# A change to a kernel

A Trainium2 kernel in raw Bass. Each change is traced through the code before it is run; then its result is given, and at the end why.

## The kernel

This version passes the check below. Parts that the changes do not touch are left out, as marked.

~~~python
from contextlib import ExitStack
import concourse.bass as bass
import numpy as np
from concourse import mybir
ALU = mybir.AluOpType
ACT = mybir.ActivationFunctionType
F32 = mybir.dt.float32
BF16 = mybir.dt.bfloat16
FP16 = mybir.dt.float16
I32 = mybir.dt.int32
AX = mybir.AxisListType
P = 128
B, C, H, W = 8, 64, 16, 16
NB = B // 2
PIX = H * W
COLS = NB * PIX
HC = COLS // 2
TILES = B * PIX // P
# ... lines 19 to 21 left out
E = 8
HD = 8
SCALES = 3
SAMPLES = 36
CG = 16
FH0, FH1, FH3 = 128, 256, 256
CAP = -(-5 * B * PIX // (4 * E))
TOPK = PIX // 2 - 1
# ... lines 30 to 48 stand in the diff
for _n, _s in enumerate(SECTIONS):
    _at = 0
    for _name, _cols in _s:
# ... lines 52 to 58 stand in the diff
        def sem(name):
            return ctx.enter_context(nc.semaphore(name))
        X = sb("X", [P, COLS])
        Y = sb("Y", [P, COLS])
        SQ = sb("SQ", [P, COLS])
        SD = sb("SD", [P, COLS])
        wconst = sb("wconst", [P, WIDTH[0]])
        wbuf = [sb(f"wbuf{i}", [P, max(w for n, w in enumerate(WIDTH) if n and n % 2 == i)]) for i in range(2)]
        wsb = [wconst if n == 0 else wbuf[n % 2] for n in range(len(SECTIONS))]
        PS = ctx.enter_context(nc.psum_tensor("PS", [P, 8 * 512], F32))
        def bank(n, cols=512):
            return PS[:, n * 512:n * 512 + cols]
        def wt(name, a=0, n=None, p0=0, p1=P):
            s, at, cols = AT[name]
            n = cols - a if n is None else n
            return wsb[s][p0:p1, at + a:at + a + n]
# ... lines 75 to 89 stand in the diff
            eng.wait_ge(dve_step, steps["dve"])
        def after_act(eng, ins):
            steps["act"] += 1
            ins.then_inc(act_step, 1)
            eng.wait_ge(act_step, steps["act"])
        def after_pool(eng, ins):
            steps["pool"] += 1
            ins.then_inc(pool_step, 1)
            eng.wait_ge(pool_step, steps["pool"])
        def ln_pe(pe, n):
            for h in range(2):
# ... lines 101 to 121 stand in the diff
            return a.rearrange("p (b r w) -> p b r w", b=2, r=H)
# ... lines 123 to 135 left out
        def tok(t):
            bh, r = t // (2 * NB), t % (2 * NB)
            return slice(C * bh, C * bh + C), slice(r * P, (r + 1) * P)
        with ExitStack() as sctx, nc.Block() as block:
# ... lines 140 to 145 left out
            VKD = sb("VKD", [P, SCALES, NB, 2, P], F32, sctx)
# ... lines 147 to 154 left out
            def _(sp):
                xv = x_dram.rearrange("(g b) c p -> g c b p", g=2)
                for g in range(2):
                    sp.dma_start(X[C * g:C * g + C, :].rearrange("c (b p) -> c b p", b=NB), xv[g]).then_inc(x_in, 16)
                for n in range(3):
                    load_weights(sp, n)
# ... lines 161 to 168 left out
                    pool.tensor_scalar(DG[:, m, :], wt("ident"), wt("dw3", m, 1), None, ALU.mult).then_inc(diag, 1)
# ... lines 170 to 379 left out
        def rank_dve(dve, PR, CMP, CMP2, RANK):
# ... lines 381 to 385 left out
            after(dve, dve.tensor_tensor(CMP2[:, :, :, :], ej, ee, ALU.is_equal))
# ... lines 387 to 422 stand in the diff
                    for i in range(4):
# ... lines 424 to 427 left out
                for q in range(2):
# ... lines 429 to 431 left out
                        mm = pe.transpose(o[0:3 * E, i * P:(i + 1) * P], CW3[:, t, :, :].rearrange("p s e -> p (s e)"), IDB[:, :])
# ... lines 433 to 463 stand in the diff
                ln_act(act, 1, "epst")
# ... lines 465 to 492 stand in the diff
                after(dve, dve.tensor_scalar(RANK[:, :, :], RANK[:, :, :], 2.0, None, ALU.is_lt))
                dve.tensor_tensor(LG[:, :, :], LG[:, :, :], RANK[:, :, :], ALU.mult).then_inc(cw_ready, 1)
# ... lines 495 to 500 left out
# ... lines 501 to 515 stand in the diff
# ... lines 516 to 518 left out
            PY = sb("PY", [P, TILES, 72], F32, sctx)
# ... lines 520 to 522 left out
            WC = sb("WC", [P, SAMPLES, TILES, 4], F32, sctx)
# ... lines 524 to 527 left out
            BC = sb("BC", [P, 2, 2048], FP16, sctx)
            OH = sb("OH", [P, 2, 2, 2048], FP16, sctx)
# ... lines 530 to 538 left out
            def _(sp):
                load_weights(sp, 4)
# ... lines 541 to 543 left out
            def _(pool):
                pool.memset(YP[:, :, :], 0.0).then_inc(y_pad, 1)
                for k in range(3):
                    pool.memset(HS3[k][:, :, :], 0.0).then_inc(h_pad, 1)
                for s in range(SAMPLES):
                    pool.wait_ge(u_ready, s + 1)
                    after_pool(pool, pool.tensor_tensor(V1[:, :, :, :], U[s % 2][:, :, 0:2, :], U[s % 2][:, :, 2:4, :], ALU.add))
                    if s >= 16 and s % 8 == 0:
                        pool.wait_ge(vt_ps, 4 * (s // 8 - 1))
                    pool.tensor_tensor(VAL[:, (s // 8) % 2, :, s % 8, :], V1[:, :, 0, :], V1[:, :, 1, :], ALU.add).then_inc(val_ready, 1)
                    steps["pool"] += 0
                    pool.wait_ge(val_ready, s + 1)
            @block.tensor
            def _(pe):
# ... lines 558 to 640 left out
                for bp in range(2):
# ... lines 642 to 650 stand in the diff
                ln_act(act, 2, "epsc")
                act.wait_ge(w_in[3], 16)
# ... lines 653 to 687 left out
            def _(dve):
# ... lines 689 to 694 left out
                dve.tensor_copy(IDH[:, :], wt("ident"))
# ... lines 696 to 735 left out
                        ins = dve.tensor_scalar(OH[:, s % 2, qh, :], BC[:, s % 2, :], wt("qidx", qh, 1), None, ALU.is_equal)
                    ins.then_inc(oh_ready, 1)
                def weigh(s):
# ... lines 739 to 741 left out
                    for half in range(2):
# ... lines 743 to 745 left out
                        ins = dve.tensor_tensor(o, src, w, ALU.mult)
                    ins.then_inc(u_ready, 1)
# ... lines 748 to 752 left out
                for bp in range(2):
# ... lines 754 to 761 stand in the diff
            JUNK = sb("JUNK", [P, 2, TILES, PIX], F32, sctx)
# ... lines 763 to 772 stand in the diff
            @block.tensor
            def _(pe):
# ... lines 775 to 784 stand in the diff
                    pe.matmul(bank(q), wt("ones"), DIAG[:, 4 * q:4 * q + 4, :], start=True, stop=True).then_inc(row_ps, 1)
                pe.wait_ge(dg2_ready, 1)
# ... lines 787 to 809 stand in the diff
                act.wait_ge(w_in[4], 16)
                for bp in range(2):
                    act.wait_ge(wm_ps, bp + 1)
# ... lines 813 to 828 stand in the diff
                    if t % 4 == 3:
                        ins.then_inc(dg_ready, 1)
                for t in range(TILES):
# ... lines 832 to 834 left out
                    ins = dve.scalar_tensor_tensor(out=JUNK[:, 1, t, :], in0=row, scalar=WCOL[:, t:t + 1],
# ... lines 836 to 841 left out
                for t in range(TILES):
                    ins = dve.tensor_scalar(DIAG2[:, t, :], wt("ident"), WSEL[:, t:t + 1], None, ALU.mult)
                ins.then_inc(dg2_ready, 1)
                after(dve, dve.tensor_tensor(X[:, :], X[:, :], Y[:, :], ALU.add))
                for bp in range(2):
                    c = slice(bp * HC, (bp + 1) * HC)
                    dve.wait_ge(hid_used, 4 * bp + 4)
                    dve.wait_ge(wm_in, bp + 1)
# ... lines 850 to 857 stand in the diff
            gbank = [4, 5, 6, 7, 0, 1, 2, 3]
            @block.sync
            def _(sp):
                load_weights(sp, 6)
            @block.tensor
            def _(pe):
                ln_pe(pe, 4)
                pe.wait_ge(ln_done, 10)
                pe.wait_ge(w_in[5], 16)
                for k in range(4):
                    for h in range(2):
                        pe.matmul(bank(gbank[2 * k + h]), wt("ssw", k * P, P), Y[:, h * HC:(h + 1) * HC],
                                  start=True, stop=True).then_inc(gate_ps, 1)
            @block.scalar
            def _(act):
                ln_act(act, 4, "epsc")
                act.wait_ge(w_in[5], 16)
                for k in range(4):
                    for h in range(2):
                        act.wait_ge(gate_ps, 2 * k + h + 1)
                        act.activation(GATES[k][:, h * HC:(h + 1) * HC], bank(gbank[2 * k + h]), ACT.Sigmoid,
                                       bias=wt("ssb", k, 1)).then_inc(gate_in, 1)
            @block.vector
            def _(dve):
# ... lines 882 to 889 left out
                dve.tensor_tensor(DG_[:, :], DG_[:, :], Y[:, :], ALU.mult)
# ... lines 891 to 898 stand in the diff
            WT = sb("WT", [E, PIX], F32, sctx)
# ... lines 900 to 902 left out
            BNT = [sb(f"BNT{i}", [P, E], F32, sctx) for i in range(2)]
# ... lines 904 to 912 left out
            def _(sp):
                load_weights(sp, 7)
# ... lines 915 to 988 left out
            def _(dve):
# ... lines 990 to 993 left out
                dve.tensor_copy(SEL2[:, :, :], wt("ident", 0, E, 0, E).rearrange("p (e o) -> p e o", o=1).broadcast_to([E, E, P]))
# ... lines 995 to 1010 left out
                for n in range(NU):
# ... lines 1012 to 1015 left out
                    dve.tensor_tensor(H2W[:, n % 2, :].rearrange("p (b n) -> p b n", b=2),
                                      H2[:, n % 2, :].rearrange("p (b n) -> p b n", b=2), w, ALU.mult).then_inc(weighted, 1)
                for h in range(2):
# ... lines 1019 to 1026 stand in the diff
            M = sb("M7", [P, 2, HC], F32, sctx)
            ACC = sb("ACC7", [P, COLS], F32, sctx)
            y_pad, pads, diag, ones_set, z_ps, z_in, r_ps, r_in, k_ps, k_used, o_ready, o_ps = (sem("s7_" + n) for n in (
# ... lines 1030 to 1033 left out
            def _(sp):
                load_weights(sp, 8)
            @block.gpsimd
            def _(pool):
                pool.memset(YP[:, :, :], 0.0).then_inc(y_pad, 1)
                for b in (ZP, OP):
                    pool.memset(b[:, :, :], 0.0).then_inc(pads, 1)
                pool.wait_ge(w_in[7], 16)
                for i, name in enumerate(("dwi", "dwo")):
                    for m in range(9):
                        pool.tensor_scalar(DGI[:, 9 * i + m, :], wt("ident"), wt(name, m, 1), None, ALU.mult).then_inc(diag, 1)
# ... lines 1045 to 1071 left out
            def _(act):
                ln_act(act, 6, "epsc")
                act.wait_ge(w_in[7], 16)
                act.wait_ge(pads, 1)
                for h in range(2):
                    act.wait_ge(z_ps, h + 1)
                    act.activation(pair(ZP, h, 2, 2), images(bank(4 + h)), ACT.Identity, bias=wt("dbi")).then_inc(z_in, 1)
                for h in range(2):
                    act.wait_ge(r_ps, h + 1)
                    act.activation(R[0:32, h * HC:(h + 1) * HC], bank(6 + h)[0:32, :], ACT.Relu, bias=wt("bred", 0, 1, 0, 32)).then_inc(r_in, 1)
            @block.vector
            def _(dve):
# ... lines 1084 to 1089 left out
                for n in range(18):
# ... lines 1091 to 1094 left out
                    dve.tensor_tensor(images(o), images(bank(n % 4)), pair(ZP, h, 1 + k // 3, 1 + k % 3), ALU.mult).then_inc(k_used, 1)
# ... lines 1096 to 1100 left out
                for h in range(2):
# ... lines 1102 to 1109 stand in the diff
            CMP2 = sb("CMP28", [P, TILES, E, E], F32, sctx)
            RANK = sb("RANK8", [P, TILES, E], F32, sctx)
            OH8 = sb("OH8", [P, TILES, E], F32, sctx)
# ... lines 1113 to 1120 stand in the diff
            MASK = sb("MASK8", [P, HC], I32, sctx)
            (g_ps, g_exp, g_sum, oh_ready, cum_ps, nm_ready, t_ps, t_in, yu_in, scale_ready, sc_ps, sc_in, hid_ps, hid_in_a, hid_in_v,
# ... lines 1123 to 1139 stand in the diff
                pe.matmul(bank(6, P), wt("tri"), oh, start=True, stop=True)
                pe.matmul(bank(7, P), wt("ones"), oh, start=True, stop=True).then_inc(cum_ps, 1)
                for k in range(2):
# ... lines 1143 to 1145 left out
                    for q in range(4):
                        for i in range(4):
                            mm = pe.transpose(bank(q)[0:E, i * P:(i + 1) * P], (OH8, RANK)[k][:, 4 * q + i, :], wt("ident"))
                        mm.then_inc(t_ps, 1)
# ... lines 1150 to 1186 stand in the diff
                act.activation(LG[:, :, :], LG[:, :, :], ACT.Exp).then_inc(g_sum, 1)
# ... lines 1188 to 1197 stand in the diff
                    act.activation(HID[:, n % 4, :], bank(2 + n % 4), ACT.Relu, bias=wt("b1_3", 2 * e + m, 1)).then_inc(hid_in_a, 1)
                for bp in range(2):
                    act.wait_ge(sc_ps, bp + 1)
                    act.activation(SCB[:, bp * HC:(bp + 1) * HC], bank(6 + bp), ACT.Copy).then_inc(sc_in, 1)
            @block.vector
            def _(dve):
                ln_dve(dve, 7, flat)
                dve.wait_ge(w_in[8], 16)
# ... lines 1206 to 1212 stand in the diff
                dve.tensor_scalar(OH8[:, :, :], RANK[:, :, :], 1.0, None, ALU.is_lt).then_inc(oh_ready, 1)
# ... lines 1214 to 1228 left out
                after(dve, dve.tensor_tensor(GATE[:, 0, :], GATE[:, 0, :], GATE[:, 1, :], ALU.mult))
                for t in range(TILES):
# ... lines 1231 to 1237 stand in the diff
                    dve.tensor_scalar(HID[:, n % 4, :], bank(2 + n % 4), wt("b1_3", 2 * e + m, 1), 0.0, ALU.add, ALU.max).then_inc(hid_in_v, 1)
# ... lines 1239 to 1252 left out
                    after(dve, dve.tensor_tensor(X[:, c], X[:, c], FIN[:, 1, :], ALU.add))
# ... lines 1254 to 1261 stand in the diff
                sp.wait_ge(stored, 32)
def pack_weights(v):
    packs = [np.zeros((P, w), np.float32) for w in WIDTH]
    def put(name, a, p0=0, at=0):
        a = np.asarray(a)
        a = a.reshape(a.shape[0], -1)
        s, c0, cols = AT[name]
        assert at + a.shape[1] <= cols, name
        packs[s][p0:p0 + a.shape[0], c0 + at:c0 + at + a.shape[1]] = a
    def twice(name, a, at=0):
        a = np.asarray(a)
        put(name, a.reshape(a.shape[0], -1), 0, at)
        put(name, a.reshape(a.shape[0], -1), 64, at)
    def diag2(name, a, at=0, width=None):
        width = width or a.shape[1]
        put(name, a, 0, at)
# ... lines 1278 to 1291 stand in the diff
    put("epsb", np.full((P, 1), 1e-3, f))
    ch = [np.array([g * 24 + j * HD + e for g in range(8) for e in range(HD)]) for j in range(3)]
# ... lines 1294 to 1302 left out
    for s, (w, b) in enumerate((("qkv_w", "qkv_b"), ("pw3_w", "pw3_b"), ("pw5_w", "pw5_b"))):
# ... lines 1304 to 1309 left out
        for j in range(3):
# ... lines 1311 to 1316 left out
            twice("pwkv", np.concatenate([m[1], m[2]], 1), ((s - 1) * 3 + j) * P)
    for s in range(SCALES):
# ... lines 1319 to 1332 stand in the diff
    for m in range(9):
# ... lines 1334 to 1339 left out
    for h in range(2):
        py = (pix // W + h * H // 2)[:, None] + (tap // 3 - 1)[None]
        px = (pix % W)[:, None] + (tap % 3 - 1)[None]
        put("pos", np.concatenate([py, px], 1).astype(f), 0, h * 72)
# ... lines 1344 to 1361 stand in the diff
    twice("wr2", v["L2_ffn_Wr"])
# ... lines 1363 to 1376 left out
    for k in range(9):
        a = np.broadcast_to(v["L3_conv_w_span"][k][:, None], (16, C))
        put("span", a, 0, k * P)
        put("span", a, 16, k * P + C)
# ... lines 1381 to 1387 stand in the diff
    for e in range(E):
# ... lines 1389 to 1400 stand in the diff
    nc = bacc.Bacc("TRN2", target_bir_lowering=False, num_devices=1)
    arrays = {"x_dram": np.ascontiguousarray(v["x"]).reshape(B, C, PIX)}
    x_dram = nc.dram_tensor("x_dram", (B, C, PIX), F32, kind="ExternalInput").ap()
    packs = []
    for n, a in enumerate(pack_weights(v)):
# ... lines 1406 to 1411 stand in the diff
~~~

## The check

Each version is built for the chip and then run in the instruction-level simulator with its race detector on. The run must end, and the outputs must be finite and agree with the reference within bounds. A version can fail by a data race, a semaphore race, a deadlock, NaN or inf, wrong values, a read of memory that it has not written, or a refusal by the build. The simulator fills memory that was never written with NaN and refuses most reads of bytes that still belong to an earlier tile.

## Change 1, to the kernel above

~~~diff
--- before.py
+++ after.py
@@ -30,19 +30,19 @@
 GSCALE = 4096.0
 BIG = 1.0e30
 SECTIONS = [
-    [("center", P), ("mean", P), ("ident", P), ("ones", P), ("half", 192), ("before", E * E), ("epsc", 1), ("epst", 1), ("epsa", 1), ("epsb", 1)],
+    [("center", P), ("mean32", 32), ("spread", 4 * P), ("ident", P), ("ones", P), ("before", E * E), ("epsc", 1), ("epst", 1), ("epsa", 1), ("epsb", 1)],
     [("wq3", 3 * P), ("bq3", 3), ("wkv", P), ("bkv", SCALES * P), ("dw5", 75), ("db5", 3), ("dw3", 27), ("db3", 3),
      ("pwq", 6 * P), ("bqq", 3), ("pwkv", 6 * P), ("proj", 3 * P), ("bproj", 1), ("vkmask", P)],
-    [("gate0", E), ("gb0", E), ("w1_0", E * FH0), ("b1_0", E), ("w2_0", E * 192), ("b2_0", 192),
+    [("gate0", 2 * E), ("gb0", E), ("w1_0", E * 2 * FH0), ("b1_0", E), ("w2_0", E * C), ("b2_0", C),
      ("sel24", E)],
     [("c1w", 9 * P), ("c1b", 1), ("c2w", 9 * 72), ("c2b", 72), ("pos", 2 * 72),
-     ("qidx", 2), ("wd", 5 * 192)],
-    [("wr1", 1), ("br1", 1), ("before1", 2 * PIX), ("w1_1", FH1), ("b1_1", 2), ("w2_1", 2 * 192), ("b2_1", 1)],
+     ("qidx", 2), ("wd", 5 * C)],
+    [("wr1", 2), ("br1", 1), ("before1", 2 * PIX), ("w1_1", 2 * FH1), ("b1_1", 2), ("w2_1", 2 * C), ("b2_1", 1)],
     [("ssw", 4 * P), ("ssb", 4)],
     [("wr2", E), ("br2", E), ("w1_2", E * P), ("w2_2", E * P), ("wo_2", E * P), ("bn1", 5 * E),
      ("bn2", 5 * E), ("bo2", P)],
     [("dwi", 9), ("dbi", 1), ("red", 32), ("bred", 1), ("span", 9 * P), ("dwo", 9), ("dbo", 1)],
-    [("gate3", E), ("gb3", E), ("tri", P), ("w1_3", E * FH3), ("b1_3", E * 2), ("w2_3", E * 2 * 192), ("b2_3", 192)],
+    [("gate3", 2 * E), ("gb3", E), ("tri", P), ("w1_3", E * FH3), ("b1_3", E * 2), ("w2_3", E * 2 * C), ("b2_3", C)],
 ]
 AT = {}
 WIDTH = []
@@ -52,7 +52,7 @@
         AT[_name] = (_n, _at, _cols)
         _at += _cols
     WIDTH.append(_at)
-def build(nc, x_dram, packs, out_dram, stages=8):
+def build(nc, x_dram, packs, out_dram):
     with ExitStack() as ctx:
         def sb(name, shape, dt=F32, where=None):
             return (where or ctx).enter_context(nc.sbuf_tensor(name, shape, dt))
@@ -75,15 +75,14 @@
         x_in = sem("x_in")
         w_in = [sem(f"w_in{n}") for n in range(len(SECTIONS))]
         stored = sem("stored")
-        ln_centered, ln_squared, ln_var, ln_sd, ln_done = (sem(n) for n in (
-            "ln_centered", "ln_squared", "ln_var", "ln_sd", "ln_done"))
+        ln_centered, ln_squared, ln_var, ln_sd, ln_rstd, ln_spread, ln_placed, ln_done = (sem(n) for n in (
+            "ln_centered", "ln_squared", "ln_var", "ln_sd", "ln_rstd", "ln_spread", "ln_placed", "ln_done"))
         dve_step = sem("dve_step")
         act_step = sem("act_step")
         pool_step = sem("pool_step")
         steps = {"dve": 0, "act": 0, "pool": 0}
         def load_weights(sp, n):
-            if n < len(SECTIONS) and n <= stages:
-                sp.dma_start(wsb[n][:, 0:WIDTH[n]], packs[n]).then_inc(w_in[n], 16)
+            sp.dma_start(wsb[n][:, 0:WIDTH[n]], packs[n]).then_inc(w_in[n], 16)
         def after(eng, ins):
             steps["dve"] += 1
             ins.then_inc(dve_step, 1)
@@ -101,21 +100,37 @@
                 pe.matmul(bank(h), wt("center"), X[:, h * HC:(h + 1) * HC], start=True, stop=True).then_inc(ln_centered, 1)
             for h in range(2):
                 pe.wait_ge(ln_squared, 2 * n + h + 1)
-                pe.matmul(bank(2 + h), wt("mean"), SQ[:, h * HC:(h + 1) * HC], start=True, stop=True).then_inc(ln_var, 1)
+                for q in range(4):
+                    mm = pe.matmul(bank(2 + h, P)[32 * q:32 * q + 32, :], wt("mean32"), SQ[:, h * HC + q * P:h * HC + (q + 1) * P],
+                                   start=True, stop=True, tile_position=(0, 32 * q))
+                mm.then_inc(ln_var, 1)
+            for h in range(2):
+                pe.wait_ge(ln_rstd, 2 * n + h + 1)
+                for q in range(4):
+                    mm = pe.matmul(bank(2 + h)[:, q * P:(q + 1) * P], wt("spread", q * P, P), SD[:, h * P:(h + 1) * P],
+                                   start=True, stop=True)
+                mm.then_inc(ln_spread, 1)
         def ln_act(act, n, eps):
             for h in range(2):
                 act.wait_ge(ln_centered, 2 * n + h + 1)
                 act.activation(SQ[:, h * HC:(h + 1) * HC], bank(h), ACT.Square).then_inc(ln_squared, 1)
             for h in range(2):
                 act.wait_ge(ln_var, 2 * n + h + 1)
-                act.activation(SD[:, h * HC:(h + 1) * HC], bank(2 + h), ACT.Sqrt, bias=wt(eps)).then_inc(ln_sd, 1)
+                act.activation(SD[:, h * P:(h + 1) * P], bank(2 + h, P), ACT.Sqrt, bias=wt(eps)).then_inc(ln_sd, 1)
         def ln_dve(dve, n, out_of):
             for h in range(2):
-                c = slice(h * HC, (h + 1) * HC)
+                o, view = out_of(h)
+                dve.wait_ge(ln_centered, 2 * n + h + 1)
+                dve.tensor_copy(o, view(bank(h))).then_inc(ln_placed, 1)
+            for h in range(2):
+                c = slice(h * P, (h + 1) * P)
                 dve.wait_ge(ln_sd, 2 * n + h + 1)
-                after(dve, dve.reciprocal(SD[:, c], SD[:, c]))
+                dve.reciprocal(SD[:, c], SD[:, c]).then_inc(ln_rstd, 1)
+            for h in range(2):
                 o, view = out_of(h)
-                dve.tensor_tensor(o, view(bank(h)), view(SD[:, c]), ALU.mult).then_inc(ln_done, 1)
+                dve.wait_ge(ln_placed, 2 * n + h + 1)
+                dve.wait_ge(ln_spread, 2 * n + h + 1)
+                dve.tensor_tensor(o, o, view(bank(2 + h)), ALU.mult).then_inc(ln_done, 1)
         def flat(h):
             return Y[:, h * HC:(h + 1) * HC], lambda a: a
         def images(a):
@@ -387,36 +402,38 @@
             after(dve, dve.tensor_tensor(CMP2[:, :, :, :], CMP2[:, :, :, :], low, ALU.mult))
             after(dve, dve.tensor_tensor(CMP[:, :, :, :], CMP[:, :, :, :], CMP2[:, :, :, :], ALU.add))
             after(dve, dve.tensor_reduce(RANK[:, :, :], CMP[:, :, :, :], AX.X, ALU.add))
-        if stages >= 2:
-          with ExitStack() as sctx, nc.Block() as block:
+        with ExitStack() as sctx, nc.Block() as block:
             LG = sb("LG", [P, TILES, E], F32, sctx)
             RED = sb("RED", [P, TILES], F32, sctx)
             CMP = sb("CMP", [P, TILES, E, E], F32, sctx)
             CMP2 = sb("CMP2", [P, TILES, E, E], F32, sctx)
             RANK = sb("RANK", [P, TILES, E], F32, sctx)
             CW3 = sb("CW3", [P, TILES, 3, E], BF16, sctx)
-            CWT = sb("CWT", [E, TILES * P], F32, sctx)
-            CWT3 = sb("CWT3", [3 * E, TILES * P], BF16, sctx)
-            SELB = sb("SELB", [3 * E, E * P], BF16, sctx)
+            CWT = sb("CWT", [P, TILES * P], F32, sctx)
+            CWT3 = sb("CWT3", [P, TILES * P], BF16, sctx)
+            SELB = sb("SELB", [P, E * P], BF16, sctx)
             IDB = sb("IDB", [P, P], BF16, sctx)
             HID = sb("HID", [P, 2, HC], F32, sctx)
-            HS = sb("HS", [P, 2, HC], F32, sctx)
+            HS = sb("HS", [P, 4, HC], F32, sctx)
             g_ps, g_exp, g_sum, cw_ready, cwt_ps, cwt_in, hid_ps, hid_in, bc_ps, hs_ready, hs_used, f0_ps, cast0, cwt3_ps = (
                 sem(n) for n in ("g_ps", "g_exp", "g_sum", "cw_ready", "cwt_ps", "cwt_in", "hid_ps", "hid_in",
                                  "bc_ps", "hs_ready", "hs_used", "f0_ps", "cast0", "cwt3_ps"))
             CH = 4
+            zeroed = sem("zeroed")
             @block.sync
             def _(sp):
                 load_weights(sp, 3)
+            @block.gpsimd
+            def _(pool):
+                pool.memset(CWT[:, :], 0.0).then_inc(zeroed, 1)
+                pool.memset(CWT3[:, :], 0.0).then_inc(zeroed, 1)
             @block.tensor
             def _(pe):
                 ln_pe(pe, 1)
                 pe.wait_ge(ln_done, 4)
                 pe.wait_ge(w_in[2], 16)
-                for t in range(TILES):
-                    pp, cc = tok(t)
-                    mm = pe.matmul(bank(4 + t // 8)[:, (t % 8) * E:(t % 8 + 1) * E], Y[pp, cc],
-                                   wt("gate0", 0, E, pp.start, pp.stop), start=True, stop=True)
+                for r in range(TILES // 2):
+                    mm = pe.matmul(bank(4)[:, r * 2 * E:(r + 1) * 2 * E], Y[:, r * P:(r + 1) * P], wt("gate0"), start=True, stop=True)
                 mm.then_inc(g_ps, 1)
                 pe.wait_ge(cw_ready, 1)
                 for q in range(4):
@@ -433,31 +450,31 @@
                     mm.then_inc(cwt3_ps, 1)
                 pe.wait_ge(cwt_in, 6)
                 def up(n):
-                    e, c = n // CH, n % CH
-                    bh, bp = c // 2, c % 2
-                    pp = slice(C * bh, C * bh + C)
-                    if n >= 2:
-                        pe.wait_ge(hid_in, n - 1)
-                        pe.wait_ge(hs_ready, n - 1)
-                    pe.matmul(bank(2 + n % 2), wt("w1_0", e * FH0, FH0, pp.start, pp.stop), Y[pp, bp * HC:(bp + 1) * HC],
+                    e, bp, bh = n // CH, (n // 2) % 2, n % 2
+                    if n >= 3:
+                        pe.wait_ge(hid_in, n - 2)
+                        pe.wait_ge(hs_ready, n - 2)
+                    pe.matmul(bank(2 + n % 3), wt("w1_0", (2 * e + bh) * FH0, FH0), Y[:, bp * HC:(bp + 1) * HC],
                               start=True, stop=True).then_inc(hid_ps, 1)
-                    pe.matmul(bank(4 + n % 2), SELB[:, e * P:(e + 1) * P], CWT3[:, c * HC:(c + 1) * HC],
+                    pe.matmul(bank(5 + n % 3), SELB[:, e * P:(e + 1) * P], CWT3[:, (2 * bh + bp) * HC:(2 * bh + bp + 1) * HC],
                               start=True, stop=True).then_inc(bc_ps, 1)
                 def down(n):
-                    e, c = n // CH, n % CH
-                    bh, bp = c // 2, c % 2
-                    pe.wait_ge(hs_ready, n + 1)
-                    pe.matmul(bank(bp), wt("w2_0", e * 192 + (C if bh == 0 else 0), P), HS[:, n % 2, :],
-                              start=(e == 0 and bh == 0), stop=False).then_inc(hs_used, 1)
+                    e, bp = n // CH, (n // 2) % 2
+                    for bh in range(2):
+                        pe.wait_ge(hs_ready, n + bh + 1)
+                        pe.matmul(bank(bp)[C * bh:C * bh + C, :], wt("w2_0", e * C, C), HS[:, (n + bh) % 4, :],
+                                  start=(e == 0), stop=False).then_inc(hs_used, 1)
                 up(0)
-                for n in range(E * CH):
-                    if n + 1 < E * CH:
-                        up(n + 1)
+                up(1)
+                for n in range(0, E * CH, 2):
+                    if n + 2 < E * CH:
+                        up(n + 2)
+                        up(n + 3)
                     down(n)
                 for bp in range(2):
                     for bh in range(2):
-                        mm = pe.matmul(bank(bp), wt("b2_0", C if bh == 0 else 0, P, 0, E), CWT[:, (2 * bh + bp) * HC:(2 * bh + bp + 1) * HC],
-                                       start=False, stop=(bh == 1))
+                        mm = pe.matmul(bank(bp)[C * bh:C * bh + C, :], wt("b2_0"), CWT[:, (2 * bh + bp) * HC:(2 * bh + bp + 1) * HC],
+                                       start=False, stop=True)
                     mm.then_inc(f0_ps, 1)
             @block.scalar
             def _(act):
@@ -465,28 +482,30 @@
                 act.wait_ge(w_in[2], 16)
                 act.wait_ge(g_exp, 1)
                 act.activation(LG[:, :, :], LG[:, :, :], ACT.Exp).then_inc(g_sum, 1)
+                act.wait_ge(zeroed, 2)
                 for q in range(4):
                     act.wait_ge(cwt_ps, q + 1)
-                    act.activation(CWT[:, q * HC:(q + 1) * HC], bank(q)[0:E, :], ACT.Copy).then_inc(cwt_in, 1)
+                    act.activation(CWT[0:E, q * HC:(q + 1) * HC], bank(q)[0:E, :], ACT.Copy).then_inc(cwt_in, 1)
                 for q in range(2):
                     act.wait_ge(cwt3_ps, q + 1)
-                    act.activation(CWT3[:, q * 1024:(q + 1) * 1024], bank(4 + q).bitcast(BF16)[0:3 * E, :], ACT.Copy).then_inc(cwt_in, 1)
+                    act.activation(CWT3[0:3 * E, q * 1024:(q + 1) * 1024], bank(4 + q).bitcast(BF16)[0:3 * E, :], ACT.Copy).then_inc(cwt_in, 1)
                 for n in range(E * CH):
                     act.wait_ge(hid_ps, n + 1)
                     if n >= 2:
                         act.wait_ge(hs_ready, n - 1)
-                    act.activation(HID[:, n % 2, :], bank(2 + n % 2), ACT.Gelu, bias=wt("b1_0", n // CH, 1)).then_inc(hid_in, 1)
+                    act.activation(HID[:, n % 2, :], bank(2 + n % 3), ACT.Gelu, bias=wt("b1_0", n // CH, 1)).then_inc(hid_in, 1)
             @block.vector
             def _(dve):
                 ln_dve(dve, 1, flat)
                 dve.wait_ge(w_in[2], 16)
-                sel = wt("sel24", 0, E, 0, 3 * E).rearrange("p (e o) -> p e o", o=1).broadcast_to([3 * E, E, P])
+                sel = wt("sel24").rearrange("p (e o) -> p e o", o=1).broadcast_to([P, E, P])
                 dve.tensor_copy(SELB[:, :].rearrange("p (e m) -> p e m", e=E), sel).then_inc(cast0, 1)
                 dve.tensor_copy(IDB[:, :], wt("ident"))
                 dve.wait_ge(g_ps, 1)
                 for bh in range(2):
                     gb = wt("gb0").rearrange("p (o e) -> p o e", o=1).broadcast_to([P, 8, E])
-                    ins = dve.tensor_tensor(LG[:, 8 * bh:8 * bh + 8, :], bank(4 + bh, 8 * E).rearrange("p (t e) -> p t e", e=E), gb, ALU.add)
+                    raw = bank(4, TILES * E).rearrange("p (r h e) -> p h r e", h=2, e=E)
+                    ins = dve.tensor_tensor(LG[:, 8 * bh:8 * bh + 8, :], raw[:, bh], gb, ALU.add)
                 after(dve, ins)
                 softmax_dve(dve, LG, RED, TILES, g_exp, 1, g_sum)
                 rank_dve(dve, LG, CMP, CMP2, RANK)
@@ -501,15 +520,14 @@
                 for n in range(E * CH):
                     dve.wait_ge(hid_in, n + 1)
                     dve.wait_ge(bc_ps, n + 1)
-                    if n >= 2:
-                        dve.wait_ge(hs_used, n - 1)
-                    dve.tensor_tensor(HS[:, n % 2, :], bank(4 + n % 2), HID[:, n % 2, :], ALU.mult).then_inc(hs_ready, 1)
+                    if n >= 4:
+                        dve.wait_ge(hs_used, n - 3)
+                    dve.tensor_tensor(HS[:, n % 4, :], bank(5 + n % 3), HID[:, n % 2, :], ALU.mult).then_inc(hs_ready, 1)
                 for bp in range(2):
                     c = slice(bp * HC, (bp + 1) * HC)
                     dve.wait_ge(f0_ps, bp + 1)
                     dve.tensor_tensor(X[:, c], bank(bp), X[:, c], ALU.add)
-        if stages >= 3:
-          with ExitStack() as sctx, nc.Block() as block:
+        with ExitStack() as sctx, nc.Block() as block:
             VTA = sb("VTA", [P, 5, TILES * P], F32, sctx)
             front = VTA[:, :, :].rearrange("p n c -> p (n c)")
             YP = front[:, 0:PROWS * PW].rearrange("p (r w) -> p r w", w=PW)
@@ -642,9 +660,9 @@
                     for ch in range(5):
                         rows = P if ch < 4 else 64
                         for bh in range(2):
-                            mm = pe.matmul(bank(2 + bp), wt("wd", ch * 192 + (C if bh == 0 else 0), P, 0, rows),
+                            mm = pe.matmul(bank(2 + bp)[C * bh:C * bh + C, :], wt("wd", ch * C, C, 0, rows),
                                            VTA[0:rows, ch, (2 * bh + bp) * HC:(2 * bh + bp + 1) * HC],
-                                           start=(ch == 0 and bh == 0), stop=(ch == 4 and bh == 1))
+                                           start=(ch == 0), stop=(ch == 4))
                     mm.then_inc(dc_ps, 1)
             @block.scalar
             def _(act):
@@ -754,8 +772,7 @@
                     c = slice(bp * HC, (bp + 1) * HC)
                     dve.wait_ge(dc_ps, bp + 1)
                     dve.scalar_tensor_tensor(out=X[:, c], in0=bank(2 + bp), scalar=0.0, in1=X[:, c], op0=ALU.max, op1=ALU.add)
-        if stages >= 4:
-          with ExitStack() as sctx, nc.Block() as block:
+        with ExitStack() as sctx, nc.Block() as block:
             WCOL = sb("WCOL", [P, TILES], F32, sctx)
             WSEL = sb("WSEL", [P, TILES], F32, sctx)
             CNT = sb("CNT", [P, 2, TILES], F32, sctx)
@@ -763,10 +780,10 @@
             DIAG = sb("DIAG", [P, TILES, P], F32, sctx)
             DIAG2 = sb("DIAG2", [P, TILES, P], F32, sctx)
             WMB = sb("WMB", [P, COLS], F32, sctx)
-            HID = sb("HID1", [P, 2, HC], F32, sctx)
+            HID = sb("HID1", [P, 4, HC], F32, sctx)
             w_ps, dg_ready, row_ps, dg2_ready, wm_ps, wm_in, hid_ps, hid_in, hid_used, f_ps = (sem("s4_" + n) for n in (
                 "w_ps", "dg_ready", "row_ps", "dg2_ready", "wm_ps", "wm_in", "hid_ps", "hid_in", "hid_used", "f_ps"))
-            UNITS = [(bh, bp, m) for bp in range(2) for bh in range(2) for m in range(2)]
+            UNITS = [(bh, bp, m) for bp in range(2) for m in range(2) for bh in range(2)]
             @block.sync
             def _(sp):
                 load_weights(sp, 5)
@@ -775,10 +792,8 @@
                 ln_pe(pe, 3)
                 pe.wait_ge(ln_done, 8)
                 pe.wait_ge(w_in[4], 16)
-                for t in range(TILES):
-                    pp, cc = tok(t)
-                    mm = pe.matmul(bank(4 + t // 8)[:, t % 8:t % 8 + 1], Y[pp, cc], wt("wr1", 0, 1, pp.start, pp.stop),
-                                   start=True, stop=True)
+                for r in range(TILES // 2):
+                    mm = pe.matmul(bank(4)[:, r * 2:(r + 1) * 2], Y[:, r * P:(r + 1) * P], wt("wr1"), start=True, stop=True)
                 mm.then_inc(w_ps, 1)
                 for q in range(4):
                     pe.wait_ge(dg_ready, q + 1)
@@ -787,23 +802,26 @@
                 for bp in range(2):
                     for bh in range(2):
                         q = 2 * bh + bp
-                        mm = pe.matmul(bank(6 + bp), wt("half", C if bh == 0 else 0, P), DIAG2[:, 4 * q:4 * q + 4, :],
-                                       start=(bh == 0), stop=(bh == 1))
+                        mm = pe.matmul(bank(6 + bp)[C * bh:C * bh + C, :], wt("ones", 0, C), DIAG2[:, 4 * q:4 * q + 4, :],
+                                       start=True, stop=True)
                     mm.then_inc(wm_ps, 1)
                 def up(n):
                     bh, bp, m = UNITS[n]
                     if n >= 2:
                         pe.wait_ge(hid_in, n - 1)
-                    pe.matmul(bank(2 + n % 2), wt("w1_1", m * P, P, C * bh, C * bh + C),
-                              Y[C * bh:C * bh + C, bp * HC:(bp + 1) * HC], start=True, stop=True).then_inc(hid_ps, 1)
+                    pe.matmul(bank(2 + n % 2), wt("w1_1", bh * FH1 + m * P, P),
+                              Y[:, bp * HC:(bp + 1) * HC], start=True, stop=True).then_inc(hid_ps, 1)
                 up(0)
-                for n, (bh, bp, m) in enumerate(UNITS):
-                    if n + 1 < len(UNITS):
-                        up(n + 1)
-                    pe.wait_ge(hid_in, n + 1)
-                    mm = pe.matmul(bank(bp), wt("w2_1", m * 192 + (C if bh == 0 else 0), P), HID[:, n % 2, :],
-                                   start=(bh == 0 and m == 0), stop=(bh == 1 and m == 1))
-                    mm.then_inc(hid_used, 1)
+                up(1)
+                for n in range(0, len(UNITS), 2):
+                    if n + 2 < len(UNITS):
+                        up(n + 2)
+                        up(n + 3)
+                    for i in range(2):
+                        bh, bp, m = UNITS[n + i]
+                        pe.wait_ge(hid_in, n + i + 1)
+                        pe.matmul(bank(bp)[C * bh:C * bh + C, :], wt("w2_1", m * C, C), HID[:, (n + i) % 4, :],
+                                  start=(m == 0), stop=(m == 1)).then_inc(hid_used, 1)
             @block.scalar
             def _(act):
                 ln_act(act, 3, "epst")
@@ -813,16 +831,17 @@
                     act.activation(WMB[:, bp * HC:(bp + 1) * HC], bank(6 + bp), ACT.Copy).then_inc(wm_in, 1)
                 for n, (bh, bp, m) in enumerate(UNITS):
                     act.wait_ge(hid_ps, n + 1)
-                    if n >= 2:
-                        act.wait_ge(hid_used, n - 1)
-                    act.activation(HID[:, n % 2, :], bank(2 + n % 2), ACT.Gelu_apprx_tanh, bias=wt("b1_1", m, 1)).then_inc(hid_in, 1)
+                    if n >= 4:
+                        act.wait_ge(hid_used, n - 3)
+                    act.activation(HID[:, n % 4, :], bank(2 + n % 2), ACT.Gelu_apprx_tanh, bias=wt("b1_1", m, 1)).then_inc(hid_in, 1)
             @block.vector
             def _(dve):
                 ln_dve(dve, 3, flat)
                 dve.wait_ge(w_in[4], 16)
                 dve.wait_ge(w_ps, 1)
                 for bh in range(2):
-                    ins = dve.tensor_scalar(WCOL[:, 8 * bh:8 * bh + 8], bank(4 + bh, 8), wt("br1"), None, ALU.add)
+                    raw = bank(4, TILES).rearrange("p (r h) -> p h r", h=2)
+                    ins = dve.tensor_scalar(WCOL[:, 8 * bh:8 * bh + 8], raw[:, bh], wt("br1"), None, ALU.add)
                 after(dve, ins)
                 for t in range(TILES):
                     ins = dve.tensor_scalar(DIAG[:, t, :], wt("ident"), WCOL[:, t:t + 1], None, ALU.mult)
@@ -850,8 +869,7 @@
                     after(dve, dve.scalar_tensor_tensor(out=SQ[:, c], in0=bank(bp), scalar=wt("b2_1"), in1=WMB[:, c],
                                                         op0=ALU.add, op1=ALU.mult))
                     dve.tensor_tensor(X[:, c], X[:, c], SQ[:, c], ALU.add)
-        if stages >= 5:
-          with ExitStack() as sctx, nc.Block() as block:
+        with ExitStack() as sctx, nc.Block() as block:
             GATES = [sb(f"GATE{k}", [P, COLS], F32, sctx) for k in range(4)]
             ST = sb("ST", [P, COLS], F32, sctx)
             gate_ps, gate_in = sem("s5_gate_ps"), sem("s5_gate_in")
@@ -891,8 +909,7 @@
                 after(dve, dve.tensor_tensor(CG_[:, :], CG_[:, :], ST[:, :], ALU.mult))
                 after(dve, dve.tensor_tensor(X[:, :], X[:, :], DG_[:, :], ALU.add))
                 dve.tensor_tensor(X[:, :], X[:, :], CG_[:, :], ALU.add)
-        if stages >= 6:
-          with ExitStack() as sctx, nc.Block() as block:
+        with ExitStack() as sctx, nc.Block() as block:
             SUM = sb("SUM", [P, PIX], F32, sctx)
             LG = sb("LG2", [P, 2, E], F32, sctx)
             RED = sb("RED2", [P, 2], F32, sctx)
@@ -1019,8 +1036,7 @@
                     c = slice(h * HC, (h + 1) * HC)
                     dve.wait_ge(f_ps, h + 1)
                     dve.tensor_tensor(X[:, c], bank(h), X[:, c], ALU.add)
-        if stages >= 7:
-          with ExitStack() as sctx, nc.Block() as block:
+        with ExitStack() as sctx, nc.Block() as block:
             YP, ZP, OP = (sb(n, [P, PROWS, PW], F32, sctx) for n in ("YP7", "ZP7", "OP7"))
             DGI = sb("DGI", [P, 18, P], F32, sctx)
             R = sb("R", [33, COLS], F32, sctx)
@@ -1102,8 +1118,7 @@
                     c = slice(h * HC, (h + 1) * HC)
                     dve.wait_ge(o_ps, h + 1)
                     dve.scalar_tensor_tensor(out=X[:, c], in0=bank(4 + h), scalar=wt("dbo"), in1=X[:, c], op0=ALU.add, op1=ALU.add)
-        if stages >= 8:
-          with ExitStack() as sctx, nc.Block() as block:
+        with ExitStack() as sctx, nc.Block() as block:
             LG = sb("LG8", [P, TILES, E], F32, sctx)
             RED = sb("RED8", [P, TILES], F32, sctx)
             CMP = sb("CMP8", [P, TILES, E, E], F32, sctx)
@@ -1113,8 +1128,8 @@
             TOT = sb("TOT", [P, 3, TILES, E], F32, sctx)
             GATE = sb("GATE8", [P, 2, TILES], F32, sctx)
             DIAG = sb("DIAG8", [P, TILES, P], F32, sctx)
-            YU = sb("YU", [C + E, TILES * P], F32, sctx)
-            OHT = sb("OHT", [E, TILES * P], F32, sctx)
+            YU = sb("YU", [P, TILES * P], F32, sctx)
+            OHT = sb("OHT", [P, TILES * P], F32, sctx)
             SCB = sb("SCB", [P, COLS], F32, sctx)
             HID = sb("HID8", [P, 4, HC], F32, sctx)
             FIN = sb("FIN", [P, 4, HC], F32, sctx)
@@ -1123,17 +1138,20 @@
              hid_used, f_ps) = (sem("s8_" + n) for n in (
                 "g_ps", "g_exp", "g_sum", "oh_ready", "cum_ps", "nm_ready", "t_ps", "t_in", "yu_in", "scale_ready", "sc_ps", "sc_in",
                 "hid_ps", "hid_in_a", "hid_in_v", "hid_used", "f_ps"))
-            UNITS = [(e, m, c) for e in range(E) for c in range(4) for m in range(2)]
+            UNITS = [(e, m, bp, bh) for e in range(E) for bp in range(2) for m in range(2) for bh in range(2)]
             NU = len(UNITS)
+            zeroed = sem("s8_zeroed")
+            @block.gpsimd
+            def _(pool):
+                pool.memset(YU[:, :], 0.0).then_inc(zeroed, 1)
+                pool.memset(OHT[:, :], 0.0).then_inc(zeroed, 1)
             @block.tensor
             def _(pe):
                 ln_pe(pe, 7)
                 pe.wait_ge(ln_done, 16)
                 pe.wait_ge(w_in[8], 16)
-                for t in range(TILES):
-                    pp, cc = tok(t)
-                    mm = pe.matmul(bank(4 + t // 8)[:, (t % 8) * E:(t % 8 + 1) * E], Y[pp, cc],
-                                   wt("gate3", 0, E, pp.start, pp.stop), start=True, stop=True)
+                for r in range(TILES // 2):
+                    mm = pe.matmul(bank(4)[:, r * 2 * E:(r + 1) * 2 * E], Y[:, r * P:(r + 1) * P], wt("gate3"), start=True, stop=True)
                 mm.then_inc(g_ps, 1)
                 pe.wait_ge(oh_ready, 1)
                 oh = OH8[:, :, :].rearrange("p t e -> p (t e)")
@@ -1150,37 +1168,40 @@
                 pe.wait_ge(t_in, 8)
                 pe.wait_ge(yu_in, 2)
                 def up(n):
-                    e, m, c = UNITS[n]
+                    e, m, bp, bh = UNITS[n]
                     if n >= 4:
                         pe.wait_ge((hid_in_a, hid_in_v)[n % 2], n // 2 - 1)
-                    pe.matmul(bank(2 + n % 4), wt("w1_3", e * FH3 + m * P, P, 0, C + E), YU[:, c * HC:(c + 1) * HC],
+                    pe.matmul(bank(2 + n % 4), wt("w1_3", e * FH3 + m * P, P), YU[:, (2 * bh + bp) * HC:(2 * bh + bp + 1) * HC],
                               start=True, stop=True).then_inc(hid_ps, 1)
                 up(0)
                 up(1)
-                for n, (e, m, c) in enumerate(UNITS):
-                    bh, bp = c // 2, c % 2
+                for n in range(0, NU, 2):
                     if n + 2 < NU:
                         up(n + 2)
-                    pe.wait_ge((hid_in_a, hid_in_v)[n % 2], n // 2 + 1)
-                    pe.matmul(bank(bp), wt("w2_3", (2 * e + m) * 192 + (C if bh == 0 else 0), P), HID[:, n % 4, :],
-                              start=(e == 0 and m == 0 and bh == 0), stop=False).then_inc(hid_used, 1)
+                        up(n + 3)
+                    for i, hid_in in enumerate((hid_in_a, hid_in_v)):
+                        e, m, bp, bh = UNITS[n + i]
+                        pe.wait_ge(hid_in, n // 2 + 1)
+                        pe.matmul(bank(bp)[C * bh:C * bh + C, :], wt("w2_3", (2 * e + m) * C, C), HID[:, (n + i) % 4, :],
+                                  start=(e == 0 and m == 0), stop=False).then_inc(hid_used, 1)
                 for bp in range(2):
                     for bh in range(2):
-                        mm = pe.matmul(bank(bp), wt("b2_3", C if bh == 0 else 0, P, 0, E),
-                                       OHT[:, (2 * bh + bp) * HC:(2 * bh + bp + 1) * HC], start=False, stop=(bh == 1))
+                        mm = pe.matmul(bank(bp)[C * bh:C * bh + C, :], wt("b2_3"),
+                                       OHT[:, (2 * bh + bp) * HC:(2 * bh + bp + 1) * HC], start=False, stop=True)
                     mm.then_inc(f_ps, 1)
                 pe.wait_ge(scale_ready, 1)
                 for bp in range(2):
                     for bh in range(2):
                         q = 2 * bh + bp
-                        mm = pe.matmul(bank(6 + bp), wt("half", C if bh == 0 else 0, P), DIAG[:, 4 * q:4 * q + 4, :],
-                                       start=(bh == 0), stop=(bh == 1))
+                        mm = pe.matmul(bank(6 + bp)[C * bh:C * bh + C, :], wt("ones", 0, C), DIAG[:, 4 * q:4 * q + 4, :],
+                                       start=True, stop=True)
                     mm.then_inc(sc_ps, 1)
             @block.scalar
             def _(act):
                 ln_act(act, 7, "epst")
                 act.wait_ge(w_in[8], 16)
                 act.wait_ge(ln_done, 16)
+                act.wait_ge(zeroed, 2)
                 for bh in range(2):
                     act.activation(YU[0:C, bh * COLS:(bh + 1) * COLS], Y[C * bh:C * bh + C, :], ACT.Copy).then_inc(yu_in, 1)
                 act.wait_ge(g_exp, 1)
@@ -1188,10 +1209,10 @@
                 for k in range(2):
                     for q in range(4):
                         act.wait_ge(t_ps, 4 * k + q + 1)
-                        o = OHT[:, q * HC:(q + 1) * HC] if k == 0 else YU[C:C + E, q * HC:(q + 1) * HC]
+                        o = OHT[0:E, q * HC:(q + 1) * HC] if k == 0 else YU[C:C + E, q * HC:(q + 1) * HC]
                         act.activation(o, bank(q)[0:E, :], ACT.Copy).then_inc(t_in, 1)
                 for n in range(0, NU, 2):
-                    e, m, c = UNITS[n]
+                    e, m, bp, bh = UNITS[n]
                     act.wait_ge(hid_ps, n + 1)
                     if n >= 4:
                         act.wait_ge(hid_used, n - 3)
@@ -1206,7 +1227,8 @@
                 dve.wait_ge(g_ps, 1)
                 for bh in range(2):
                     gb = wt("gb3").rearrange("p (o e) -> p o e", o=1).broadcast_to([P, 8, E])
-                    ins = dve.tensor_tensor(LG[:, 8 * bh:8 * bh + 8, :], bank(4 + bh, 8 * E).rearrange("p (t e) -> p t e", e=E), gb, ALU.add)
+                    raw = bank(4, TILES * E).rearrange("p (r h e) -> p h r e", h=2, e=E)
+                    ins = dve.tensor_tensor(LG[:, 8 * bh:8 * bh + 8, :], raw[:, bh], gb, ALU.add)
                 after(dve, ins)
                 softmax_dve(dve, LG, RED, TILES, g_exp, 1, g_sum)
                 rank_dve(dve, LG, CMP, CMP2, RANK)
@@ -1231,7 +1253,7 @@
                     ins = dve.tensor_scalar(DIAG[:, t, :], wt("ident"), GATE[:, 0, t:t + 1], None, ALU.mult)
                 ins.then_inc(scale_ready, 1)
                 for n in range(1, NU, 2):
-                    e, m, c = UNITS[n]
+                    e, m, bp, bh = UNITS[n]
                     dve.wait_ge(hid_ps, n + 1)
                     if n >= 4:
                         dve.wait_ge(hid_used, n - 3)
@@ -1254,8 +1276,6 @@
         with nc.Block() as block:
             @block.sync
             def _(sp):
-                for n in range(min(stages, 8) + 1):
-                    sp.wait_ge(w_in[n], 16)
                 ov = out_dram.rearrange("(g b) c p -> g c b p", g=2)
                 for g in range(2):
                     sp.dma_start(ov[g], X[C * g:C * g + C, :].rearrange("c (b p) -> c b p", b=NB)).then_inc(stored, 16)
@@ -1278,14 +1298,15 @@
         put(name, a, 64 if a.shape[0] == 64 else a.shape[0], at + width)
     def rows(name, a, at=0):
         put(name, np.broadcast_to(np.asarray(a).reshape(1, -1), (P, np.asarray(a).size)), 0, at)
-    def middle(name, a, at):
-        put(name, a, 0, at + 64)
     f = np.float32
     eye = np.eye(P, dtype=f)
     blocks = np.kron(np.eye(2, dtype=f), np.ones((C, C), f))
     put("ident", eye)
     put("center", eye - blocks / C)
-    put("mean", blocks / C)
+    put("mean32", np.kron(np.eye(2, dtype=f), np.full((C, 16), 1.0 / C, f)))
+    for q in range(4):
+        for bh in range(2):
+            put("spread", np.ones((1, C), f), 32 * q + 16 * bh, q * P + C * bh)
     put("epsc", np.full((P, 1), 1e-6, f))
     put("epst", np.full((P, 1), 1e-5, f))
     put("epsa", np.full((P, 1), 1e-15, f))
@@ -1319,14 +1340,15 @@
         diag2("proj", v["L0_conv_proj_w"][:, s * C:(s + 1) * C, 0, 0].T, s * P)
     twice("bproj", v["L0_conv_proj_b"][:, None])
     put("vkmask", np.kron(np.eye(16, dtype=f), np.ones((HD, HD), f)))
-    twice("gate0", v["L0_ffn_gate_w"])
+    diag2("gate0", v["L0_ffn_gate_w"])
     rows("gb0", v["L0_ffn_gate_b"])
     rows("before", np.tril(np.ones((E, E), f), -1))
-    twice("w1_0", v["L0_ffn_W1"].transpose(1, 0, 2))
+    for e in range(E):
+        diag2("w1_0", v["L0_ffn_W1"][e], e * 2 * FH0)
     put("b1_0", v["L0_ffn_b1"].T)
     for e in range(E):
-        middle("w2_0", v["L0_ffn_W2"][e], e * 192)
-    middle("b2_0", v["L0_ffn_b2"], 0)
+        put("w2_0", v["L0_ffn_W2"][e], 0, e * C)
+    put("b2_0", v["L0_ffn_b2"])
     put("sel24", np.tile(np.eye(E, dtype=f), (3, 1)))
     c1, c2 = v["L1_conv_w1"], v["L1_conv_w2"]
     order = np.array([(s * 2 + xy) for xy in range(2) for s in range(SAMPLES)])
@@ -1344,18 +1366,17 @@
         put("qidx", (pix + h * P)[:, None].astype(f), 0, h)
     wd = v["L1_conv_wd"].reshape(C, 4, CG, 9).transpose(1, 3, 2, 0).reshape(SAMPLES * CG, C)
     for n in range(5):
-        middle("wd", wd[n * P:(n + 1) * P], n * 192)
-    twice("wr1", v["L1_ffn_wr"])
+        put("wd", wd[n * P:(n + 1) * P], 0, n * C)
+    diag2("wr1", v["L1_ffn_wr"])
     rows("br1", v["L1_ffn_br"])
     for h in range(2):
         put("before1", (np.arange(PIX)[None] < (pix + h * P)[:, None]).astype(f), 0, h * PIX)
-    twice("w1_1", v["L1_ffn_w1"])
+    diag2("w1_1", v["L1_ffn_w1"])
     put("b1_1", v["L1_ffn_b1"].reshape(2, P).T)
     for m in range(2):
-        middle("w2_1", v["L1_ffn_w2"][m * P:(m + 1) * P], m * 192)
+        put("w2_1", v["L1_ffn_w2"][m * P:(m + 1) * P], 0, m * C)
     twice("b2_1", v["L1_ffn_b2"][:, None])
     put("ones", np.ones((P, P), f))
-    put("half", np.ones((P, C), f), 0, C)
     for k in range(4):
         diag2("ssw", v["L2_conv_weight"][k * C:(k + 1) * C].T, k * P)
         twice("ssb", v["L2_conv_bias"][k * C:(k + 1) * C, None], k)
@@ -1381,7 +1402,7 @@
         put("span", np.broadcast_to(v["L3_conv_b_span"][k:k + 1, None], (1, P)), 32, k * P)
     twice("dwo", v["L3_conv_w_out"].reshape(C, 9))
     twice("dbo", v["L3_conv_b_out"][:, None])
-    twice("gate3", v["L3_ffn_gate_w"])
+    diag2("gate3", v["L3_ffn_gate_w"])
     rows("gb3", v["L3_ffn_gate_b"])
     put("tri", np.triu(np.ones((P, P), f)))
     put("w1_3", v["L3_ffn_w1"].transpose(1, 0, 2))
@@ -1389,12 +1410,10 @@
         put("w1_3", np.full((1, FH3), -BIG, f), C + e, e * FH3)
         for m in range(2):
             put("b1_3", v["L3_ffn_b1"][e, m * P:(m + 1) * P, None], 0, 2 * e + m)
-            middle("w2_3", v["L3_ffn_w2"][e, m * P:(m + 1) * P], (2 * e + m) * 192)
-    middle("b2_3", v["L3_ffn_b2"], 0)
+            put("w2_3", v["L3_ffn_w2"][e, m * P:(m + 1) * P], 0, (2 * e + m) * C)
+    put("b2_3", v["L3_ffn_b2"])
     return packs
 def kernel(**inputs):
-    return run(8, **inputs)
-def run(stages, **inputs):
     import concourse.bacc as bacc
     from concourse.bass_utils import run_bass_kernel_spmd
     v = {k: np.asarray(a) for k, a in inputs.items()}
@@ -1406,6 +1425,6 @@
         arrays[f"pack{n}_dram"] = a
         packs.append(nc.dram_tensor(f"pack{n}_dram", a.shape, F32, kind="ExternalInput").ap())
     out = nc.dram_tensor("out_dram", (B, C, PIX), F32, kind="ExternalOutput").ap()
-    build(nc, x_dram, packs, out, stages)
+    build(nc, x_dram, packs, out)
     r = run_bass_kernel_spmd(nc, [arrays], core_ids=[0])
     return r.results[0]["out_dram"].reshape(B, C, H, W)
~~~

### Trace

1. The hunks, in order.
- Sections: `mean` and `half` go; `mean32` and `spread` arrive; gate, up and down weights change width.
- `stages` is dropped, and so are the final `w_in` waits.
- Layer norm: new `ln_rstd`, `ln_spread`, `ln_placed`; variance packed into `bank(2 + h, P)`, rstd spread back over banks 2 and 3; DVE copies banks 0 and 1 early.
- Stage 2: Pool memsets of CWT/CWT3, three-bank rings 2-4 and 5-7, HS with four slots, half-bank outputs.
- Stage 3: `wd` writes half banks.
- Stage 4: `wr1` block diagonal, HID1 with four slots, new UNITS order.
- Stage 8: YU/OHT zeroed, UNITS reordered, half-bank outputs.
- Packing: `diag2` replaces `twice`, `put` replaces `middle`.

2. Packing. `diag2("gate0", ...)` puts [64, 8] at rows 0 and 64, columns 0 and 8; the width is 16. `w1_0` for e=7 starts at 1792 and its lower half ends at 2048, exactly E·2·FH0. `w1_1` has its second block at 256, read as `bh * FH1 + m * P`. `wd` ends at 5·64. `diag2("wr1", ...)` uses `a.shape[1]`, so `L1_ffn_wr` must be two-dimensional; its shape is not printed, though the neighbouring one-dimensional `L1_ffn_b2` is given `[:, None]`. Not decided by the lines shown.

3. Variance values. `mean32` is [128, 32]: columns 0-15 average half 0, columns 16-31 half 1. For q=0 the matmul puts pixels 0-127 of a 512-column half on partitions 0-31; q=3 puts pixels 384-511 on partitions 96-127, `tile_position=(0, 32 * q)`. ACT reads all 128 rows and 128 columns into `SD[:, h * P:(h + 1) * P]`. `spread` for q=3 has ones at row 96 for columns 0-63 and row 112 for columns 64-127, so each output row gets its own half's rstd. All SD rows read are written; no NaN meets a zero weight.

4. Layer norm order on banks 2 and 3. PE waits `ln_rstd` at 2n+h+1; DVE increments it after `ln_sd`, which ACT increments after reading the bank. Spread therefore writes after that read. Each spread matmul has `start=True`; the Trainium skill's PSUM page says this clears bits and not data, so the earlier column groups survive. DVE waits `ln_spread` before reading. The final multiply is ordered behind its copy by `ln_placed`.

5. Banks 0 and 1 in the same layer norm. Which accesses follow `ln_centered`? ACT: `act.wait_ge(ln_centered, 2 * n + h + 1)` then `act.activation(SQ[...], bank(h), ACT.Square)`. DVE: `dve.wait_ge(ln_centered, 2 * n + h + 1)` then `dve.tensor_copy(o, view(bank(h)))`. For n=1, h=0 both wait for value 3, both read all 128 partitions of bank 0, and no line makes either wait for the other. Previously DVE reached `bank(h)` only after `ln_sd`, which followed Square through `ln_squared` and `ln_var`; that chain is gone for the copy. The bytes are only read, so neither value depends on order in plain memory terms. The PSUM page is stricter: ScalarE read with VectorE read on one bank and quadrant raises a collision and returns wrong data. This stays open as an unordered bank conflict, repeated for h=1 and for each shown call.

6. Stage 2 rings. `up(3)` waits `hid_in` 1 and `hs_ready` 1, so unit 0 has left banks 2 and 5. `up(31)` waits 29, freeing unit 28's banks. Loop n=0: up(2), up(3), then down(0) waits `hs_ready` 1 and 2. DVE unit 4 waits `hs_used` 1, which down(0) supplies before up(6). At n=16, up(18) and up(19) wait 16 and 17; unit 16 on DVE needs `hs_used` 13, given by down(12). The last down waits 31 and 32. HID slot n%2 is reused after `hs_ready` n-1. No cycle appears.

7. Stage 2 data. Could rows above 24 be unwritten? Pool zeroes CWT and CWT3, ACT waits `zeroed` 2 before its partial writes, and PE waits `cwt_in` 6. SELB's full rows come from a `sel24` pack that starts as `np.zeros`. Gate logits at `bank(4)` column r·16+h·8+e match `raw[:, bh]`. Bank 4 is reused for transposes only after `cw_ready`.

8. Half-bank accumulation. For bp=0, bh=0 starts on partitions 0-63, then bh=1 starts on 64-127. The PSUM page limits a start's clearing to the written quadrants, so the second start leaves the first group intact. `wd` at ch=4 uses 64 rows on both operands; each half starts at ch=0. Outputs at partitions 0 and 64 are legal column positions.

9. Stage 4. up(2) and up(3) wait `hid_in` 1 and 2; ACT unit 4 waits `hid_used` 1, after down of unit 0. Middle n=4: up(6) waits 5, up(7) waits 6, both reachable with `hid_used` at 4. The last pair waits 7 and 8. The first four units all have bp=0, so DVE's `4 * bp + 4` still names the finished bank. DIAG2 with `wt("ones", 0, C)` supplies both halves.

10. Stage 8. up(4) waits `hid_in_a` 1, up(5) `hid_in_v` 1; ACT unit 4 waits `hid_used` 1. Middle up(32) waits 15 on the ACT counter, which means unit 28 is done. NU is 64; up(63) waits 30, unit 59 done. Start at e=0, m=0 occurs once per bp and bh. YU rows 72-127 are zeroed before ACT's writes, and PE reads after `t_in` 8 and `yu_in` 2. OHT is ordered the same way.

11. Removed waits and space. Every printed stage waits for its own section; the unseen stage heads cannot be checked. wconst grows from 772 to 996 floats, while section 8 falls from 5472 to 3304, so weight space drops overall. HS and HID1 add 4 KiB each to stages holding no printed pressure near the limit. Uses of the removed names in left-out lines cannot be seen.

12. Weighing. Rings, zeroing, weight layout and accumulation agree with the code. The concern that stands is step 5: two engines released by one semaphore onto the same PSUM bank, met first in any layer norm. Whether the detector counts two reads as a conflict is uncertain, which leaves a pass quite possible; on the bank rule stated, a data race by bank conflict is the forecast, with the unseen shape of `L1_ffn_wr` a distant second.

Verdict before the run: it fails with a data race (chance of passing: 50 in 100).

### Result

The version failed with a data race.

~~~text
PsumBankConflict: PSUM bank conflict (core 0): Activation READ(PS) and the earlier DVE READ(PS) both use PSUM bank 0, partitions 0-31, and nothing orders them: the earlier instruction is DVE instruction #1 and engine Activation is only synchronized with DVE instructions through #0.
Prior Instruction I-492 : DVE TensorCopy wait:S[ln_centered]>=1 out=[dt.float32@Y_set:[[1024, 128], [1, 512]]] in=[dt.float32@PS_set:[[4096, 128], [1, 512]]]  update:S[ln_placed]++1
Current Instruction I-428 : ACT Activation wait:S[ln_centered]>=1 out=[dt.float32@SQ_set:[[1024, 128], [1, 512]]] in=[dt.float32@PS_set:[[4096, 128], [1, 512]], 0, 1, 0] func=ActivationFunctionType.Square  update:S[ln_squared]++1
~~~

## Trying a fix

Step 5 found it: `I-428`, the ACT Square, and `I-492`, the DVE TensorCopy, both wait only for `ln_centered` 1 and read PS bank 0, partitions 0-31. A repair must order the reads; the Square already signals `ln_squared`, so the copy can wait for that.

~~~diff
--- before.py
+++ after.py
@@ -121,5 +121,5 @@
             for h in range(2):
                 o, view = out_of(h)
-                dve.wait_ge(ln_centered, 2 * n + h + 1)
+                dve.wait_ge(ln_squared, 2 * n + h + 1)
                 dve.tensor_copy(o, view(bank(h))).then_inc(ln_placed, 1)
             for h in range(2):
~~~

The copy now follows the Square of its own half, for both banks and in every layer norm, and through it the centering matmul. Square needs nothing from DVE, so no cycle arises, and no count or space changes. The packs are made before `build`, so the shape of `L1_ffn_wr` has already passed. What remains is a later fault that the first one hid, likeliest in left-out stage code. Chance of passing: 84 in 100.

The patched version passed the check.

The run confirms that ordering the copy behind the Square of its own half closes the conflict and that no other fault appears in the check; the patched version was not run on a chip. The patch cures the fault. It gives up the overlap of Square and copy on one bank, which is the overlap the rule forbids, and it fixes which of the two reads comes first; the Square of one half may still overlap the copy of the other half, which lies in another bank. The one line in `ln_dve` serves every layer norm that calls it, so no other printed place needs mending.

## Why change 1 failed

The rule comes from the message and the Trainium skill's PSUM page: two engines on one bank and quadrant collide, reads against reads included. Before the change, DVE read `bank(h)` only after `ln_sd`, which follows Square through `ln_squared` and `ln_var`. By that page a chip is harmed when the two streams overlap: error status 1004 and mostly wrong data. This kernel on a chip: not run.

The trace in hindsight. Step 5 decided it: the shared `ln_centered` wait, the lost chain and the read-against-read rule all hold. Its value 3 for n=1, h=0 recounts; the message shows the first instance, n=0.

Step 12 doubted whether the detector counts two reads; the message settles that it does. Step 2's doubt over the shape of `L1_ffn_wr` rested on an unprinted shape. The failing version already got past `pack_weights`, which runs before `build`, and the patched version keeps `diag2("wr1", ...)`, so that second suspicion is no fault. The removed names and the stage heads that step 11 left to unseen lines also pass in the patched version.

To carry over. When a change moves a VectorE read of a PSUM bank earlier, check that it is still ordered against every access of another engine to the same bank and quadrant, whichever semaphores release the two; two reads by different engines need an order there as well.
